# TensorE one-hot aggregation helpers restructured (group and raw-group products, further passes), with line wrapping and a constant moved elsewhere

A Trainium2 kernel in raw Bass, reviewed for correctness before it was run.

## The reference

~~~python
import numpy as np
import jax
import jax.numpy as jnp
def _softmax(x, axis=-1):
    return jax.nn.softmax(x, axis=axis)
def _gelu(x):
    return jax.nn.gelu(x, approximate=True)
def _silu(x):
    return jax.nn.silu(x)
def _sigmoid(x):
    return jax.nn.sigmoid(x)
def _layernorm(x, axis=-1, eps=1e-05):
    m = jnp.mean(x, axis=axis, keepdims=True)
    v = jnp.var(x, axis=axis, keepdims=True)
    return (x - m) / jnp.sqrt(v + eps)
def _scatter_add(tgt, idx, src, axis=0):
    return tgt.at[idx].add(src)
def _segment_sum(src, seg, n):
    return jax.ops.segment_sum(src, seg, n)
kernel_name = 'mk_gnn_preln_d1_gnn_r8_93fdd7'
def setup_inputs(seed: int=0):
    np.random.seed(seed)
    _w = jnp.asarray
    def _rec_inputs():
        import jax
        import jax.numpy as jnp
        _gk = jax.random.key(seed)
        x = -0.000202 + 1 * jax.random.normal(jax.random.fold_in(_gk, 1), (6250, 128), jnp.float32)
        _s = jax.random.randint(jax.random.fold_in(_gk, 2), (100000,), 0, 6250, jnp.int32)
        _d = jax.random.randint(jax.random.fold_in(_gk, 3), (100000,), 0, 6250, jnp.int32)
        _loop = jnp.arange(6250, dtype=jnp.int32)
        src = jnp.concatenate([_s, _d, _loop])
        dst = jnp.concatenate([_d, _s, _loop])
        _o = jnp.argsort(dst, stable=True)
        src = src[_o]
        dst = dst[_o]
        edge_type_3 = jax.random.randint(jax.random.fold_in(_gk, 12), (206250,), 0, 3, jnp.int32)
        node_type_3 = jax.random.randint(jax.random.fold_in(_gk, 13), (6250,), 0, 3, jnp.int32)
        return (x, src, dst, edge_type_3, node_type_3)
    x, src, dst, edge_type_3, node_type_3 = _rec_inputs()
    def _L0_gnn_setup():
        import jax, jax.numpy as jnp
        import numpy as np
        N_NODES = 6250
        N_EDGES = 100000
        D = 128
        T = 3
        NODE_IN = D + T * D
        key = jax.random.key(seed)
        ks = jax.random.split(key, 8)
        scale = 0.05
        return {'node_feature': jax.random.normal(ks[0], (N_NODES, D), jnp.float32), 'W_e': jax.random.normal(ks[1], (T, D, D), jnp.float32) * scale, 'b_e': jnp.zeros((T, D), jnp.float32), 'W_n': jax.random.normal(ks[2], (T, D, NODE_IN), jnp.float32) * scale, 'b_n': jnp.zeros((T, D), jnp.float32), 'edge_src': jax.random.randint(ks[3], (N_EDGES,), 0, N_NODES, jnp.int32), 'edge_dst': jax.random.randint(ks[4], (N_EDGES,), 0, N_NODES, jnp.int32), 'edge_type': jax.random.randint(ks[5], (N_EDGES,), 0, T, jnp.int32), 'node_type': jax.random.randint(ks[6], (N_NODES,), 0, T, jnp.int32)}
    _L0_gnn_all = _L0_gnn_setup()
    _L0_gnn_in = {k: v for k, v in _L0_gnn_all.items() if k in ('W_e', 'b_e', 'W_n', 'b_n')}
    del _L0_gnn_all
    return {'x': x, 'src': src, 'dst': dst, 'edge_type_3': edge_type_3, 'node_type_3': node_type_3, 'L0_gnn_W_e': _L0_gnn_in['W_e'], 'L0_gnn_b_e': _L0_gnn_in['b_e'], 'L0_gnn_W_n': _L0_gnn_in['W_n'], 'L0_gnn_b_n': _L0_gnn_in['b_n']}
def reference(x, src, dst, edge_type_3, node_type_3, L0_gnn_W_e, L0_gnn_b_e, L0_gnn_W_n, L0_gnn_b_n):
    import jax
    import jax.numpy as jnp
    def _L0_gnn_ref(node_feature, W_e, b_e, W_n, b_n, edge_src, edge_dst, edge_type, node_type):
        import jax, jax.numpy as jnp
        import numpy as np
        N_NODES = 6250
        N_EDGES = 100000
        D = 128
        T = 3
        NODE_IN = D + T * D
        N, Din = node_feature.shape
        n_types = W_e.shape[0]
        out_dim = W_e.shape[1]
        src = node_feature[edge_src]
        parts = [jax.nn.relu(node_feature)]
        for t in range(n_types):
            msg = jax.nn.relu(src @ W_e[t].T + b_e[t])
            msg = jnp.where((edge_type == t)[:, None], msg, jnp.zeros((), msg.dtype))
            parts.append(jax.ops.segment_sum(msg, edge_dst, num_segments=N))
        agg = jnp.concatenate(parts, axis=1)
        updated = jnp.zeros((N, out_dim), node_feature.dtype)
        for t in range(n_types):
            o = agg @ W_n[t].T + b_n[t]
            updated = jnp.where((node_type == t)[:, None], o, updated)
        return updated + node_feature
    h = jnp.maximum(_layernorm(x, axis=-1), 0.0)
    x = x + _L0_gnn_ref(h, L0_gnn_W_e, L0_gnn_b_e, L0_gnn_W_n, L0_gnn_b_n, src, dst, edge_type_3, node_type_3)
    return x
_drawn_inputs = setup_inputs
def setup_inputs(seed=0):
    import zlib
    import numpy as np
    out = dict(_drawn_inputs(seed))
    spreads = {'L0_gnn_b_e': (0.0, 0.1), 'L0_gnn_b_n': (0.0, 0.1)}
    factors = {}
    for name, (base, spread) in spreads.items():
        noise = np.random.default_rng([zlib.crc32(name.encode()), seed]).standard_normal(out[name].shape)
        drawn = base * np.exp(spread * noise) if base else spread * noise
        out[name] = jnp.asarray(drawn.astype(out[name].dtype))
    for name, factor in factors.items():
        out[name] = (out[name] * factor).astype(out[name].dtype)
    return out
~~~

## The kernel before

This version passed the check below.

Parts that the change does not touch are left out, as marked.

~~~python
import concourse.bass as bass
from concourse import mybir
from contextlib import ExitStack
F32 = mybir.dt.float32
I32 = mybir.dt.int32
ALU = mybir.AluOpType
ACT = mybir.ActivationFunctionType
AX_X = mybir.AxisListType.X
P = 128
T = 3
EPS = 1e-5
TPG = 4
GE = TPG * P
SLOTS = 8
WIN = 32
WC = WIN * T
PAD_TYPE = -100000
UN = 4
BF16 = mybir.dt.bfloat16
CHUNKS = (8, 24)
FAR = 1 << 20
def build(nc, x, src, dst, etype, ntype, w_e, b_e, w_n, b_n, out):
    N, D = x.shape
    E = src.shape[0]
    NB = -(-N // P)
    NF = N // P
    NR = N - NF * P
    G = -(-E // GE)
    GF = E // GE
    ER = E - GF * GE
    GB = -(-G // P)
    TD = T * D
    IT = NB - 1
    GT = IT * SLOTS
    K = G - GT
    AW = max(N + WIN, NB * P) * T
    NP = D // P + T
    MB = 64
    PB = P.bit_length() - 1
    assert 1 < K < IT - 1 and IT < MB and MB * SLOTS == GB * P
    assert GT // P == GB - 1 and GF == G - 1 and K < P
    assert SLOTS >= 2 * TPG and 4 * TPG * WC == T * NP * D
    assert D == P and NR and ER and NB % UN == 1 and GF < GB * P
    table = nc.dram_tensor("message_table", [N, TD], F32, kind="Internal").ap()
    table_rows = table.rearrange("n (t d) -> (n t) d", t=T)
    with ExitStack() as ctx:
        def sb(name, shape, dt=F32):
            return ctx.enter_context(nc.sbuf_tensor(name, shape, dt))
        def sem(name):
            return ctx.enter_context(nc.semaphore(name))
        acc = sb("acc", [P, AW])
        xb = sb("xb", [P, NB * D])
        rows = sb("rows", [P, SLOTS, TPG, D])
        raw = sb("raw", [P, K, TPG, D])
        onehot = sb("onehot", [P, 4, TPG, WC])
        onehot_raw = sb("onehot_raw", [P, TPG, WC])
        onehot_x = sb("onehot_x", [P, TPG, WC])
        iota_w = sb("iota_w", [P, WC])
        iota_p = sb("iota_p", [P, P])
        iota_c = sb("iota_c", [P, 1])
        ident = sb("ident", [P, P])
        EW = GB * GE
# ... lines 63 to 68 left out
        span = sb("span", [P, GB])
        idx = sb("idx", [P, G, TPG], I32)
        idx_raw = sb("idx_raw", [P, K, TPG], I32)
        key = sb("key", [P, G, TPG])
        idx_now = sb("idx_now", [P, SLOTS, TPG], I32)
        key_x = sb("key_x", [P, 2, TPG])
        ctrl = sb("ctrl", [1, 2, G], I32)
# ... lines 76 to 79 left out
        bound = sb("bound", [1, MB])
        spare = rows[:, :, :, :].rearrange("p s u d -> p (s u d)")
        we_raw = spare[:, 0:TD].rearrange("p (t i) -> p t i", t=T)
        be = spare[0:T, TD:2 * TD]
        be_p = spare[0:T, 2 * TD:4 * TD].rearrange("t (k o) -> t k o", k=2)
        raw_f32 = spare[0:K, 6 * TD:6 * TD + GE]
        be_h = spare[0:T, 4 * TD:4 * TD + 3 * TD // 2].bitcast(BF16).rearrange("t (k o) -> t k o", k=3)
        wn_raw = onehot[:, :, :, :].rearrange("p a u w -> p (a u w)").rearrange("p (t i) -> p t i", t=T)
        weT = sb("weT", [P, TD])
        wnT = sb("wnT", [P, NP, TD])
# ... lines 90 to 92 left out
        bn = sb("bn", [P, TD])
        nt_raw = onehot_x[:, :, :].rearrange("p u w -> p (u w)")[:, 0:P].bitcast(I32)
        nt_f = sb("nt_f", [P, P])
        ntT = sb("ntT", [P, NB])
        mask = sb("mask", [P, T, NB])
        stats = sb("stats", [P, 4, 6])
        mv = sb("mv", [P, NB, 2])
        std = sb("std", [P, NB])
# ... lines 101 to 109 left out
        hT = sb("hT", [P, 4, P])
        msg = sb("msg", [P, 4, TD])
        h_own = sb("h_own", [P, D])
        hT_own = sb("hT_own", [P, P])
        own_sum = sb("own_sum", [P, TD])
        stage = sb("stage", [P, T, P])
        psT = [ctx.enter_context(nc.psum_tensor(f"psT{i}", [P, 512], F32)) for i in range(2)]
        psM = [ctx.enter_context(nc.psum_tensor(f"psM{i}", [P, 512], F32)) for i in range(2)]
        psE = [ctx.enter_context(nc.psum_tensor(f"psE{i}", [P, 512], F32)) for i in range(4)]
        psH = [psM[0], psM[1], psE[2], psE[3]]
        edges_in = sem("edges_in")
        x_in = [sem(f"x_in{i}") for i in range(3)]
# ... lines 122 to 157 left out
        tab_out = [sem(f"tab_out{i}") for i in range(4)]
        idx_st = sem("idx_st")
        landed = [sem(f"landed{i}") for i in range(SLOTS)]
        hot_ok = sem("hot_ok")
        grp_mm = sem("grp_mm")
# ... lines 163 to 195 left out
        def later(i, first=1):
            return not isinstance(i, int) or i >= first
        def steps(eng, first, last, unroll, step):
            loops = (last - first) // unroll
            if loops > 1:
# ... lines 201 to 206 left out
        EDGE_LOADS = 3 * (GB + 1) + 1
        CUTS = (0,) + CHUNKS + (NB,)
        block = ctx.enter_context(nc.Block())
        @block.sync
        def _(sp):
# ... lines 212 to 219 left out
            for a, e0 in ((e_src, src), (e_typ, etype), (e_dst, dst)):
                for b in range(GB):
                    m, n = K if b == 0 and e0 is src else 0, min(P, GF - b * P)
                    sp.dma_start(a[m:n, b, :], e0[(b * P + m) * GE:(b * P + n) * GE]
                                 .rearrange("(r j) -> r j", j=GE)).then_inc(edges_in, 16)
# ... lines 225 to 229 left out
            with sp.Fori(0, NF // UN) as r:
                for s in range(UN):
                    sp.wait_ge(tab_msg[s], r + 1)
                    sp.dma_start(table[bass.ds(r * (UN * P) + s * P, P), :], msg[:, s, :]).then_inc(tab_out[s], 16)
            sp.wait_ge(tab_msg[0], NF // UN + 1)
            sp.dma_start(table[NF * P:N, :], msg[0:NR, 0, :]).then_inc(tab_out[0], 16)
            with sp.Fori(0, NF) as i:
                sp.wait_ge(fin_ok, i + 2)
                sp.dma_start(out[bass.ds(i * P, P), :], xb[:, blk(i)]).then_inc(fin_out, 16)
            sp.wait_ge(fin_ok, NB + 1)
            sp.dma_start(out[NF * P:N, :], xb[0:NR, blk(NF)]).then_inc(fin_out, 16)
            sp.wait_ge(fin_out, 16 * NB)
        @block.gpsimd
        def _(pool):
# ... lines 244 to 250 left out
            pool.memset(e_dst[:, GB - 1, :], FAR).then_inc(pads, 1)
            pool.iota(iota_w[:, :], [[1, WC]], base=0, channel_multiplier=0,
                      allow_small_or_imprecise_dtypes=True).then_inc(consts, 1)
            pool.wait_ge(raw_ix, 1)
            for k in range(K):
                for u in range(TPG):
                    pool.indirect_dma_start(
                        out=raw[:, k, u, :], out_offset=None, in_=x,
                        in_offset=bass.IndirectOffsetOnAxis(ap=idx_raw[:, k, u:u + 1], axis=0),
                    ).then_inc(raw_landed, 16)
            for s in range(UN):
# ... lines 262 to 264 left out
            def gather(g, s):
                if isinstance(g, int):
                    pool.wait_ge(idx_st, g + 1)
                else:
                    pool.wait_ge(idx_st, pool.snap(due, min_val=1))
                    pool.reg_add(due, due, 1)
                for u in range(TPG):
                    pool.indirect_dma_start(
                        out=rows[:, s, u, :], out_offset=None, in_=table_rows,
                        in_offset=bass.IndirectOffsetOnAxis(ap=idx_now[:, s, u:u + 1], axis=0),
                    ).then_inc(landed[s], 16)
            steps(pool, 0, GT, SLOTS, gather)
        @block.tensor
        def _(pe):
            pe.sem_inc(fin_mm, 1)
            n = [0]
            def weight(a):
                if n[0] >= 2:
                    pe.wait_ge(w_c, n[0] - 1)
                pe.transpose(psT[n[0] % 2][:, 0:P], a, ident[:, :]).then_inc(w_t, 1)
                n[0] += 1
            pe.wait_ge(ident_ok, 1)
            pe.wait_ge(raw_f, 1)
            for u in range(TPG):
                m = pe.transpose(psE[0][:, u * K:(u + 1) * K], raw_f32[:, u * P:(u + 1) * P], ident[0:K, 0:K])
            m.then_inc(raw_ft, 1)
            pe.wait_ge(we_in, 16)
# ... lines 292 to 294 left out
            def tr(i, s):
                pe.wait_ge(h_ok, i + 1)
                pe.transpose(psT[s % 2][:, 0:P], h[:, s, :], ident[:, :]).then_inc(h_t, 1)
            def mm(i, s, turn):
                if turn is not None:
                    pe.wait_ge(tab_msg[s], turn)
                pe.matmul(psH[s][:, 0:TD], ones[:, :], be_3[:, :], start=True, stop=False)
                pe.wait_ge(hT_ok, i + 1)
# ... lines 303 to 314 left out
            for b in range(GB):
                if b >= 2:
                    pe.wait_ge(idx_c, b - 1)
                elif b == 0:
                    pe.wait_ge(raw_ix, 1)
                for u in range(TPG):
                    m = pe.transpose(psE[b % 2][:, u * P:(u + 1) * P], e_idx[:, b, u * P:(u + 1) * P], ident[:, :])
                m.then_inc(idx_t, 1)
            pe.wait_ge(key_ok, 1)
            for b in range(GB):
                if b >= 2:
                    pe.wait_ge(key_c, b - 1)
                else:
                    pe.wait_ge(idx_c, GB - 1 + b)
                for u in range(TPG):
                    m = pe.transpose(psE[b % 2][:, u * P:(u + 1) * P], e_key[:, b, u * P:(u + 1) * P], ident[:, :])
                m.then_inc(key_t, 1)
            for s in (2, 3):
                pe.wait_ge(tab_msg[s], NF // UN)
            for a, q in ((lo, 2), (span, 3)):
                for b in range(GB):
                    m = pe.matmul(psE[q][0:1, b * P:(b + 1) * P], a[:, b:b + 1], ident[:, :], start=True, stop=True)
                m.then_inc(ctl_t, 1)
            pe.wait_ge(wn_in, 16)
            for t in range(T):
                for p in range(NP):
                    weight(wn_raw[:, t, p * D:(p + 1) * D])
            pe.wait_ge(types_ok, 1)
            weight(nt_f[:, :])
            pe.wait_ge(key_c, GB)
            pe.wait_ge(ctrl_ok, 1)
            pe.wait_ge(w_c, n[0])
            for s in (0, 1):
                pe.wait_ge(tab_msg[s], NF // UN)
            pe.wait_ge(tab_msg[0], NF // UN + 1)
            passes = pe.alloc_register("passes")
            pe.reg_mov(passes, 0)
            done = pe.alloc_register("done")
            pe.reg_mov(done, 0)
            def sums(g, bank, hots, parts, arrived):
                more = pe.value_load(ctrl[0:1, 1, bass.ds(g, 1)], min_val=0, max_val=N // WIN)
                arrived()
                def products(to, hot):
                    for cols, tiles in parts:
                        for u in range(TPG):
                            m = pe.matmul(to[:, cols], tiles(u), hot[:, u, cols], start=(u == 0), stop=(u == TPG - 1))
                    return m
                with pe.If(more > 0):
                    with pe.Fori(0, more) as _k:
                        pe.reg_add(passes, passes, 1)
                        pe.wait_ge(xhot_ok, pe.snap(passes, min_val=1))
                        products(psT[0], onehot_x).then_inc(x_mm, 1)
                return lambda: products(bank, hots)
            def group(g, s):
                turn = g // SLOTS + 1 if isinstance(g, int) else None
                last = sums(K + g, psE[s % 2], onehot[:, s % 4, :, :], [(slice(0, WC), lambda u: rows[:, s, u, :])],
                            lambda: pe.wait_ge(landed[s], 16 * TPG * turn if turn
                                               else (g - s) * (16 * TPG // SLOTS) + 16 * TPG))
                pe.wait_ge(hot_ok, g + 1)
                if later(g, 2):
                    pe.wait_ge(grp_add, g - 1)
                last().then_inc(grp_mm, 1)
            def raw_transpose(r):
                pe.wait_ge(raw_h, r * TPG + TPG)
                for u in range(TPG):
                    m = pe.transpose(psE[2][:, u * P:(u + 1) * P], h[:, u, :], ident[:, :])
                m.then_inc(raw_t, 1)
            def raw_multiply(r, u):
                if u == 0:
                    pe.wait_ge(raw_hT, r + 1)
                    if later(r):
                        pe.wait_ge(raw_add, r)
                if u >= 2:
                    pe.wait_ge(raw_msg, r * TPG + (u - 1))
                pe.matmul(psE[3 - u % 2][:, 0:TD], ones[:, :], be_3[:, :], start=True, stop=False)
                pe.matmul(psE[3 - u % 2][:, 0:TD], hT[:, u, :], weT[:, :], start=False, stop=True).then_inc(raw_mm, 1)
            def raw_group(r):
                last = sums(r, psE[3], onehot_raw,
                            [(slice(t, WC, T), lambda u, t=t: msg[:, u, t * D:(t + 1) * D]) for t in range(T)],
                            lambda: pe.wait_ge(raw_msg, r * TPG + TPG))
                pe.wait_ge(raw_hot, r + 1)
                last().then_inc(raw_sum, 1)
            def own_tr(i):
                pe.wait_ge(own_h, i + 1)
                pe.transpose(psT[1][:, 0:P], h_own[:, :], ident[:, :]).then_inc(own_t, 1)
            def own_mul(i):
                pe.wait_ge(own_st, i + 1)
                if later(i):
                    pe.wait_ge(own_rd, i)
                pe.matmul(psM[0][:, 0:TD], hT_own[:, :], wnT[:, 0, :], start=True, stop=True).then_inc(own_mm, 1)
            def finish(i):
                pe.wait_ge(fin_st, i + 1)
                pe.wait_ge(fin_ok, i + 1)
                for t in range(T):
                    m = pe.matmul(psM[1][:, 0:TD], stage[:, t, :], wnT[:, 1 + t, :], start=(t == 0), stop=(t == T - 1))
                m.then_inc(fin_mm, 1)
            def finish_to(end, always):
                if always:
                    with pe.Fori(pe.snap(done, min_val=0, max_val=NB - 1), end) as i:
                        finish(i)
                    return
                with pe.If(end > pe.snap(done, min_val=0, max_val=NB - 1)):
                    with pe.Fori(pe.snap(done, min_val=0, max_val=NB - 1), end) as i:
                        finish(i)
                    pe.reg_mov(done, end)
            def round_(r, with_raw):
                last = isinstance(r, int) and r == IT - 1
                for s in range(SLOTS):
                    group(r * SLOTS + s, s)
                    if s == 2:
                        own_tr(r + 1)
                    if s == 3 and with_raw:
                        raw_transpose(r)
                    if s in (5, 6) and with_raw:
                        raw_multiply(r, (s - 5) * 2)
                        raw_multiply(r, (s - 5) * 2 + 1)
                    if s == 5:
                        own_mul(r + 1)
                    if s == 7 and with_raw:
                        raw_group(r)
                    if last and s == 4:
                        finish_to(pe.value_load(upto[0:1, IT - 1:IT], min_val=0, max_val=NF), False)
                    if s == (1 if last else 7) and later(r):
                        finish_to(pe.value_load(upto[0:1, bass.ds(r - 1, 1)], min_val=0, max_val=NF), False)
            own_tr(0)
            own_mul(0)
# ... lines 441 to 448 left out
        def _(act):
# ... lines 450 to 457 left out
            def weight(o, a):
                act.wait_ge(w_t, n[0] + 1)
                act.copy(o, psT[n[0] % 2][:, 0:a]).then_inc(w_c, 1)
                n[0] += 1
            def deviations(c):
# ... lines 463 to 465 left out
            def norm_into(o, i):
                return act.activation(o, xb[:, blk(i)], ACT.Relu, scale=rstd[:, bass.ds(i, 1)],
                                      bias=nbias[:, bass.ds(i, 1)])
            def norm(i, s):
                norm_into(h[:, s, :], i).then_inc(h_ok, 1)
            def copy_t(i, s):
                act.wait_ge(h_t, i + 1)
                if later(i, 4):
                    act.wait_ge(tab_mm, i - 3)
                act.copy(hT[:, s, :], psT[s % 2][:, 0:P]).then_inc(hT_ok, 1)
            def relu(i, s):
                act.wait_ge(tab_mm, i + 1)
                if later(i, UN):
                    act.wait_ge(tab_out[s], (i - s) * (16 // UN))
                act.activation(msg[:, s, :], psH[s][:, 0:TD], ACT.Relu).then_inc(tab_msg[s], 1)
            def step(i, s):
                if not isinstance(i, int) or i + 1 < NB:
                    norm(i + 1, (s + 1) % UN)
                copy_t(i, s)
                if s % 2 == 1:
                    relu(i - 1, s - 1)
            act.wait_ge(zeroed, 2)
            quarter = -(-(AW - 3 * EW) // 4)
            def zero_acc(q):
                a, b = 3 * EW + q * quarter, min(3 * EW + (q + 1) * quarter, AW)
                act.copy(acc[:, a:b], zero[:, 0:1].to_broadcast([P, b - a])).then_inc(acc_top, 1)
            zero_acc(0)
            zero_acc(1)
            deviations(0)
            for t in range(T):
                weight(weT[:, t * D:(t + 1) * D], P)
            act.wait_ge(norm_ok, 1)
            norm(0, 0)
            a = CHUNKS[0] - 1
            for i in range(a):
                step(i, i % UN)
            deviations(1)
            act.wait_ge(norm_ok, 2)
            b = CHUNKS[1] - 1
            steps(act, a, b, UN, step)
            deviations(2)
            act.wait_ge(norm_ok, 3)
            steps(act, b, NB - 1, UN, step)
            step(NB - 1, (NB - 1) % UN)
            relu(NB - 1, (NB - 1) % UN)
            for b in range(GB):
                k = min(P, G - b * P)
                act.wait_ge(idx_t, b + 1)
                act.copy(idx[:, b * P:b * P + k, :].rearrange("p g u -> p u g"),
                         psE[b % 2][:, :].rearrange("p (u g) -> p u g", u=TPG)[:, :, 0:k]).then_inc(idx_c, 1)
            def stage_idx(g, s):
                if later(g, SLOTS):
                    act.wait_ge(grp_mm, g - (SLOTS - 1))
                act.copy(idx_now[:, s, :], idx[:, bass.ds(K + g, 1), :].rearrange("p g u -> p (g u)")).then_inc(idx_st, 1)
            act.wait_ge(idx_c, GB)
            for g in range(SLOTS):
                stage_idx(g, g)
            zero_acc(2)
            zero_acc(3)
            for t in range(T):
                for p in range(NP):
                    weight(wnT[:, p, t * D:(t + 1) * D], P)
            weight(ntT[:, :], NB)
            done = act.alloc_register("done")
            act.reg_mov(done, 0)
            def own_norm(i):
                if later(i):
                    act.wait_ge(own_add, 4 * i - 3)
                norm_into(h_own[:, :], i).then_inc(own_h, 1)
            def own_copy(i):
                act.wait_ge(own_t, i + 1)
                if later(i):
                    act.wait_ge(own_mm, i)
                act.copy(hT_own[:, :], psT[1][:, 0:P]).then_inc(own_st, 1)
            def finish(i):
                act.wait_ge(fin_mm, i + 1)
                act.copy(stage[:, :, :],
                         acc[:, bass.ds(i * (P * T), P * T)].rearrange("p (n t) -> p t n", t=T)).then_inc(fin_st, 1)
            def finish_to(end, always):
                if always:
                    with act.Fori(act.snap(done, min_val=0, max_val=NB - 1), end) as i:
                        finish(i)
                    return
                with act.If(end > act.snap(done, min_val=0, max_val=NB - 1)):
                    with act.Fori(act.snap(done, min_val=0, max_val=NB - 1), end) as i:
                        finish(i)
                    act.reg_mov(done, end)
            def raw_deviations(r):
                act.wait_ge(raw_var, r * TPG + TPG)
                act.activation(raw_std[:, :], raw_mv[:, :, 1], ACT.Sqrt, bias=eps[:, 0:1]).then_inc(raw_dev, 1)
            def raw_normalise(r):
                act.wait_ge(raw_norm, r + 1)
                for u in range(TPG):
                    act.activation(h[:, u, :], raw[:, bass.ds(r, 1), u, :].rearrange("p k d -> p (k d)"), ACT.Relu,
                                   scale=raw_rstd[:, u:u + 1], bias=raw_nbias[:, u:u + 1]).then_inc(raw_h, 1)
            def raw_copy(r):
                act.wait_ge(raw_t, r + 1)
                act.copy(hT[:, :, :], psE[2][:, :].rearrange("p (u e) -> p u e", u=TPG)).then_inc(raw_hT, 1)
            def raw_relu(r, u):
                act.wait_ge(raw_mm, r * TPG + (u + 1))
                if u == 0 and later(r):
                    act.wait_ge(raw_sum, r)
                act.activation(msg[:, u, :], psE[3 - u % 2][:, 0:TD], ACT.Relu).then_inc(raw_msg, 1)
            def round_(r, with_raw):
                last = isinstance(r, int) and r == IT - 1
                for s in range(SLOTS):
                    if not last:
                        stage_idx((r + 1) * SLOTS + s, s)
                    if s == 0:
                        own_norm(r + 1)
# ... lines 576 to 583 left out
                    if s in (4, 5) and with_raw:
                        raw_relu(r, (s - 4) * 2)
                        raw_relu(r, (s - 4) * 2 + 1)
                    if last and s == 4:
                        act.wait_ge(grp_add, GT - SLOTS // 2)
                        finish_to(act.value_load(upto[0:1, IT - 1:IT], min_val=0, max_val=NF), False)
                    if s == (1 if last else 5) and later(r):
                        act.wait_ge(grp_add, r * SLOTS)
                        if with_raw:
                            act.wait_ge(raw_add, r)
                        finish_to(act.value_load(upto[0:1, bass.ds(r - 1, 1)], min_val=0, max_val=NF), False)
            act.wait_ge(ctrl_ok, 1)
            own_norm(0)
# ... lines 597 to 609 left out
        def _(dve):
# ... lines 611 to 627 left out
            dve.tensor_copy(idx_raw[:, :, :].rearrange("p k u -> p u k"),
                            psE[0][:, 0:TPG * K].rearrange("p (u k) -> p u k", u=TPG)).then_inc(raw_ix, 1)
            for k in range(3):
                link(dve.tensor_scalar(pick[:, k:k + 1], iota_c[0:T, 0:1], float(k), None, ALU.is_equal))
# ... lines 632 to 643 left out
            dve.scalar_tensor_tensor(out=be_3[:, :], in0=be_h[:, 2, :], scalar=pick[:, 2:3], in1=be_3[:, :],
                                     op0=ALU.mult, op1=ALU.add).then_inc(bias_ok, 1)
            def sums(i):
                dve.bn_stats(stats[:, i % 4, :], xb[:, i * D:(i + 1) * D]).then_inc(stat, 1)
            def moments(i):
                dve.wait_ge(stat, i + 1)
                return dve.bn_aggr(mv[:, i, :], stats[:, i % 4, :])
            def chunk_stats(a, b):
                sums(a)
                for i in range(a, b):
                    if i + 1 < b:
                        sums(i + 1)
                    m = moments(i)
                m.then_inc(var_ok, 1)
# ... lines 658 to 663 left out
            def relu(i, s):
                dve.wait_ge(tab_mm, i + 1)
                if later(i, UN):
                    dve.wait_ge(tab_out[s], (i - s) * (16 // UN))
                dve.tensor_scalar(msg[:, s, :], psH[s][:, 0:TD], 0.0, None, ALU.max).then_inc(tab_msg[s], 1)
            for k in range(2):
                dve.wait_ge(x_in[k], 16)
                chunk_stats(CUTS[k], CUTS[k + 1])
                inverses(k)
            dve.wait_ge(x_in[2], 32)
            i, last = CUTS[2], CUTS[3]
            sums(i)
            for j in range(1, CHUNKS[1] - 4, 2):
                relu(j, j % UN)
                for _ in range(3):
                    if i < last:
                        if i + 1 < last:
                            sums(i + 1)
                        m = moments(i)
                        i += 1
                        if i == last:
                            m.then_inc(var_ok, 1)
            inverses(2)
# ... lines 687 to 703 left out
            for b in range(GB):
                dve.wait_ge(key_t, b + 1)
                n = min(P, G - b * P)
                dve.tensor_copy(key[:, b * P:b * P + n, :].rearrange("p g u -> p u g"),
                                psE[b % 2][:, :].rearrange("p (u g) -> p u g", u=TPG)[:, :, 0:n]).then_inc(key_c, 1)
            dve.wait_ge(ctl_t, 2)
            dve.tensor_scalar(ctrl[0:1, 0, :], psE[2][0:1, 0:G], float(T), None, ALU.mult)
            link(dve.tensor_reduce(ahead[:, 0, 0:IT], psE[2][0:1, K:G].rearrange("p (r s) -> p r s", s=SLOTS),
                                   AX_X, ALU.min))
            dve.tensor_tensor(ahead[:, 0, 0:K], ahead[:, 0, 0:K], psE[2][0:1, 0:K], ALU.min)
            dve.tensor_reduce(ahead[:, 0, IT:IT + 1], psE[2][0:1, G - SLOTS // 2:G], AX_X, ALU.min)
            link(dve.tensor_copy(span_i[:, :], psE[3][0:1, 0:G]))
            dve.tensor_scalar(ctrl[0:1, 1, :], span_i[:, :], WIN.bit_length() - 1, None, ALU.arith_shift_right)
            q, d = 0, 1
# ... lines 718 to 736 left out
            dve.reg_mov(done, 0)
            hot_shape = [P, TPG, WC]
            iota_b = iota_w[:, :].unsqueeze(1).to_broadcast(hot_shape)
            def keys_of(g):
                return key[:, bass.ds(g, 1), :].rearrange("p g u -> p (g u)")
            def hot(g, s):
                if later(g, 4):
                    dve.wait_ge(grp_mm, g - 3)
                dve.tensor_tensor(onehot[:, s % 4, :, :], iota_b, keys_of(K + g).unsqueeze(2).to_broadcast(hot_shape),
                                  ALU.is_equal).then_inc(hot_ok, 1)
            def add_sums(g, last_add, bank, made, count):
                more = dve.value_load(ctrl[0:1, 1, bass.ds(g, 1)], min_val=0, max_val=N // WIN)
                col = dve.value_load(ctrl[0:1, 0, bass.ds(g, 1)], min_val=0, max_val=(N - 1) * T)
                with dve.If(more > 0):
                    dve.tensor_copy(key_x[:, 0, :], keys_of(g))
                    dve.reg_mov(at, col)
                    with dve.Fori(0, more) as _k:
                        last_add()
                        dve.reg_add(passes, passes, 1)
                        n = dve.snap(passes, min_val=1)
                        dve.drain()
                        dve.tensor_scalar(key_x[:, 1, :], key_x[:, 0, :], float(WC), None, ALU.subtract).then_inc(xkey, 1)
                        dve.wait_ge(xkey, n)
                        dve.tensor_copy(key_x[:, 0, :], key_x[:, 1, :])
                        dve.tensor_tensor(onehot_x[:, :, :], iota_b, key_x[:, 1, :].unsqueeze(2).to_broadcast(hot_shape),
                                          ALU.is_equal).then_inc(xhot_ok, 1)
                        dve.wait_ge(x_mm, n)
                        dve.reg_add(at, at, WC)
                        there = acc[:, bass.ds(dve.snap(at, min_val=0, max_val=AW - WC), WC)]
                        dve.tensor_tensor(there, psT[0][:, 0:WC], there, ALU.add).then_inc(x_add, 1)
                        dve.wait_ge(x_add, n)
                last_add()
                dve.wait_ge(made, count)
                there = acc[:, bass.ds(col, WC)]
                return dve.tensor_tensor(there, bank[:, 0:WC], there, ALU.add)
            def add(g, s, raw_before):
                def last_add():
                    if later(g):
                        dve.wait_ge(grp_add, g)
                    if raw_before is not None:
                        dve.wait_ge(raw_add, raw_before)
                add_sums(K + g, last_add, psE[s % 2], grp_mm, g + 1).then_inc(grp_add, 1)
            def raw_moments(r):
                for u in range(TPG):
                    dve.bn_stats(stats[:, u, :], raw[:, bass.ds(r, 1), u, :].rearrange("p k d -> p (k d)")).then_inc(raw_stat, 1)
                dve.wait_ge(raw_stat, r * TPG + TPG)
                dve.tensor_tensor(onehot_raw[:, :, :], iota_b, keys_of(r).unsqueeze(2).to_broadcast(hot_shape),
                                  ALU.is_equal).then_inc(raw_hot, 1)
                for u in range(TPG):
                    dve.bn_aggr(raw_mv[:, u, :], stats[:, u, :]).then_inc(raw_var, 1)
            def raw_inverses(r):
                dve.wait_ge(raw_dev, r + 1)
                dve.reciprocal(raw_rstd[:, :], raw_std[:, :]).then_inc(raw_inv, 1)
                dve.wait_ge(raw_inv, r + 1)
                dve.scalar_tensor_tensor(out=raw_nbias[:, :], in0=raw_mv[:, :, 0], scalar=-1.0, in1=raw_rstd[:, :],
                                         op0=ALU.mult, op1=ALU.mult).then_inc(raw_norm, 1)
            def raw_add_sums(r):
                add_sums(r, lambda: dve.wait_ge(grp_add, (r + 1) * SLOTS), psE[3], raw_sum, r + 1).then_inc(raw_add, 1)
            def own(i):
                dve.wait_ge(own_h, i + 1)
                dve.tensor_tensor(xb[:, blk(i)], xb[:, blk(i)], h_own[:, :], ALU.add).then_inc(own_add, 1)
                dve.wait_ge(own_mm, i + 1)
                dve.tensor_tensor(own_sum[:, :], psM[0][:, 0:TD], bn[:, :], ALU.add).then_inc(own_rd, 1)
                dve.wait_ge(own_rd, i + 1)
                for t in range(T):
                    dve.wait_ge(own_add, 4 * i + (t + 1))
                    dve.scalar_tensor_tensor(
                        out=xb[:, blk(i)], in0=own_sum[:, t * D:(t + 1) * D], scalar=mask[:, t, bass.ds(i, 1)],
                        in1=xb[:, blk(i)], op0=ALU.mult, op1=ALU.add).then_inc(own_add, 1)
            def finish(i):
                dve.wait_ge(own_add, 4 * i + 4)
                dve.wait_ge(fin_mm, i + 2)
                for t in range(T):
                    dve.scalar_tensor_tensor(
                        out=xb[:, blk(i)], in0=psM[1][:, t * D:(t + 1) * D], scalar=mask[:, t, bass.ds(i, 1)],
                        in1=xb[:, blk(i)], op0=ALU.mult, op1=ALU.add).then_inc(fin_part if t < T - 1 else fin_ok, 1)
                    if t < T - 1:
                        dve.wait_ge(fin_part, (T - 1) * i + (t + 1))
            def finish_to(end, always):
                if always:
                    with dve.Fori(dve.snap(done, min_val=0, max_val=NB - 1), end) as i:
                        finish(i)
                    return
                with dve.If(end > dve.snap(done, min_val=0, max_val=NB - 1)):
                    with dve.Fori(dve.snap(done, min_val=0, max_val=NB - 1), end) as i:
                        finish(i)
                    dve.reg_mov(done, end)
            def round_(r, with_raw):
                last = isinstance(r, int) and r == IT - 1
                for s in range(SLOTS):
                    if not last or s < SLOTS - 1:
                        hot(r * SLOTS + (s + 1), (s + 1) % SLOTS)
                    add(r * SLOTS + s, s, r if s == 0 and with_raw and later(r) else None)
                    if s == 0 and with_raw:
                        raw_moments(r)
# ... lines 832 to 835 left out
                    if s == 7 and with_raw:
                        raw_add_sums(r)
                    if last and s == 4:
                        finish_to(dve.value_load(upto[0:1, IT - 1:IT], min_val=0, max_val=NF), False)
                    if s == (1 if last else 7) and later(r):
                        finish_to(dve.value_load(upto[0:1, bass.ds(r - 1, 1)], min_val=0, max_val=NF), False)
            hot(0, 0)
            own(0)
            dve.wait_ge(raw_landed, 16 * TPG * K)
# ... lines 845 to 852 left out
_INS = ["x", "src", "dst", "edge_type_3", "node_type_3", "L0_gnn_W_e", "L0_gnn_b_e", "L0_gnn_W_n", "L0_gnn_b_n"]
def kernel(**inputs):
    import numpy as _np
    import concourse.bacc as _bacc
    from concourse import mybir as _mybir
    from concourse.bass_utils import run_bass_kernel_spmd as _run
    nc = _bacc.Bacc("TRN2", target_bir_lowering=False, num_devices=1)
    arrays, args = {}, []
    for name in _INS:
        a = _np.ascontiguousarray(inputs[name])
        arrays[f"in_{name}_dram"] = a
        args.append(nc.dram_tensor(f"in_{name}_dram", a.shape, _mybir.dt.from_np(a.dtype), kind="ExternalInput").ap())
    shape = _np.shape(inputs["x"])
    out = nc.dram_tensor("out_dram", shape, _mybir.dt.float32, kind="ExternalOutput").ap()
    build(nc, *args, out)
    r = _run(nc, [arrays], core_ids=[0])
    return r.results[0]["out_dram"]
~~~

## The change

The TensorE helper `sums` took a bank, a one-hot, a list of parts and a callback that waits for the data, and returned a closure for the last product. The change splits it into two plain helpers: `products`, which issues the matmuls, and `further_passes`, which handles groups whose destinations span more than one window. `group` and `raw_group` then state their waits in straight order: data arrival, further passes, one-hot and bank ready, final product. The rest is tidying: `BF16` moves beside the other dtypes and two long lines are wrapped.

~~~diff
--- before.py
+++ after.py
@@ -2,8 +2,9 @@
 from concourse import mybir
 from contextlib import ExitStack
 F32 = mybir.dt.float32
 I32 = mybir.dt.int32
+BF16 = mybir.dt.bfloat16
 ALU = mybir.AluOpType
 ACT = mybir.ActivationFunctionType
 AX_X = mybir.AxisListType.X
 P = 128
@@ -15,9 +16,8 @@
 WIN = 32
 WC = WIN * T
 PAD_TYPE = -100000
 UN = 4
-BF16 = mybir.dt.bfloat16
 CHUNKS = (8, 24)
 FAR = 1 << 20
 def build(nc, x, src, dst, etype, ntype, w_e, b_e, w_n, b_n, out):
     N, D = x.shape
@@ -350,31 +350,29 @@
             passes = pe.alloc_register("passes")
             pe.reg_mov(passes, 0)
             done = pe.alloc_register("done")
             pe.reg_mov(done, 0)
-            def sums(g, bank, hots, parts, arrived):
+            def products(bank, hot, parts):
+                for cols, tile in parts:
+                    for u in range(TPG):
+                        m = pe.matmul(bank[:, cols], tile(u), hot[:, u, cols], start=(u == 0), stop=(u == TPG - 1))
+                return m
+            def further_passes(g, parts):
                 more = pe.value_load(ctrl[0:1, 1, bass.ds(g, 1)], min_val=0, max_val=N // WIN)
-                arrived()
-                def products(to, hot):
-                    for cols, tiles in parts:
-                        for u in range(TPG):
-                            m = pe.matmul(to[:, cols], tiles(u), hot[:, u, cols], start=(u == 0), stop=(u == TPG - 1))
-                    return m
                 with pe.If(more > 0):
                     with pe.Fori(0, more) as _k:
                         pe.reg_add(passes, passes, 1)
                         pe.wait_ge(xhot_ok, pe.snap(passes, min_val=1))
-                        products(psT[0], onehot_x).then_inc(x_mm, 1)
-                return lambda: products(bank, hots)
+                        products(psT[0], onehot_x, parts).then_inc(x_mm, 1)
             def group(g, s):
+                parts = [(slice(0, WC), lambda u: rows[:, s, u, :])]
                 turn = g // SLOTS + 1 if isinstance(g, int) else None
-                last = sums(K + g, psE[s % 2], onehot[:, s % 4, :, :], [(slice(0, WC), lambda u: rows[:, s, u, :])],
-                            lambda: pe.wait_ge(landed[s], 16 * TPG * turn if turn
-                                               else (g - s) * (16 * TPG // SLOTS) + 16 * TPG))
+                pe.wait_ge(landed[s], 16 * TPG * turn if turn else (g - s) * (16 * TPG // SLOTS) + 16 * TPG)
+                further_passes(K + g, parts)
                 pe.wait_ge(hot_ok, g + 1)
                 if later(g, 2):
                     pe.wait_ge(grp_add, g - 1)
-                last().then_inc(grp_mm, 1)
+                products(psE[s % 2], onehot[:, s % 4, :, :], parts).then_inc(grp_mm, 1)
             def raw_transpose(r):
                 pe.wait_ge(raw_h, r * TPG + TPG)
                 for u in range(TPG):
                     m = pe.transpose(psE[2][:, u * P:(u + 1) * P], h[:, u, :], ident[:, :])
@@ -388,13 +386,13 @@
                     pe.wait_ge(raw_msg, r * TPG + (u - 1))
                 pe.matmul(psE[3 - u % 2][:, 0:TD], ones[:, :], be_3[:, :], start=True, stop=False)
                 pe.matmul(psE[3 - u % 2][:, 0:TD], hT[:, u, :], weT[:, :], start=False, stop=True).then_inc(raw_mm, 1)
             def raw_group(r):
-                last = sums(r, psE[3], onehot_raw,
-                            [(slice(t, WC, T), lambda u, t=t: msg[:, u, t * D:(t + 1) * D]) for t in range(T)],
-                            lambda: pe.wait_ge(raw_msg, r * TPG + TPG))
+                parts = [(slice(t, WC, T), lambda u, t=t: msg[:, u, t * D:(t + 1) * D]) for t in range(T)]
+                pe.wait_ge(raw_msg, r * TPG + TPG)
+                further_passes(r, parts)
                 pe.wait_ge(raw_hot, r + 1)
-                last().then_inc(raw_sum, 1)
+                products(psE[3], onehot_raw, parts).then_inc(raw_sum, 1)
             def own_tr(i):
                 pe.wait_ge(own_h, i + 1)
                 pe.transpose(psT[1][:, 0:P], h_own[:, :], ident[:, :]).then_inc(own_t, 1)
             def own_mul(i):
@@ -515,9 +513,10 @@
                          psE[b % 2][:, :].rearrange("p (u g) -> p u g", u=TPG)[:, :, 0:k]).then_inc(idx_c, 1)
             def stage_idx(g, s):
                 if later(g, SLOTS):
                     act.wait_ge(grp_mm, g - (SLOTS - 1))
-                act.copy(idx_now[:, s, :], idx[:, bass.ds(K + g, 1), :].rearrange("p g u -> p (g u)")).then_inc(idx_st, 1)
+                act.copy(idx_now[:, s, :],
+                         idx[:, bass.ds(K + g, 1), :].rearrange("p g u -> p (g u)")).then_inc(idx_st, 1)
             act.wait_ge(idx_c, GB)
             for g in range(SLOTS):
                 stage_idx(g, g)
             zero_acc(2)
@@ -777,9 +776,10 @@
                         dve.wait_ge(raw_add, raw_before)
                 add_sums(K + g, last_add, psE[s % 2], grp_mm, g + 1).then_inc(grp_add, 1)
             def raw_moments(r):
                 for u in range(TPG):
-                    dve.bn_stats(stats[:, u, :], raw[:, bass.ds(r, 1), u, :].rearrange("p k d -> p (k d)")).then_inc(raw_stat, 1)
+                    dve.bn_stats(stats[:, u, :],
+                                 raw[:, bass.ds(r, 1), u, :].rearrange("p k d -> p (k d)")).then_inc(raw_stat, 1)
                 dve.wait_ge(raw_stat, r * TPG + TPG)
                 dve.tensor_tensor(onehot_raw[:, :, :], iota_b, keys_of(r).unsqueeze(2).to_broadcast(hot_shape),
                                   ALU.is_equal).then_inc(raw_hot, 1)
                 for u in range(TPG):
~~~

## The check

The check is the build for the chip, then a run in the instruction-level simulator with its race detector on. The run must end, and the outputs must be finite and agree with the reference within bounds. The ways it can end:

A. it passes
B. a data race: two accesses to the same memory (SBUF, PSUM or DRAM) that nothing orders, a PSUM bank conflict among them
C. a semaphore race: a wait that different increments can meet, or an increment or clear that is not ordered with a wait and can change what the wait sees
D. deadlock or hang: instructions wait on each other for ever, whether the build finds the cycle, the simulator stops, or the run times out
E. NaN or inf turns up in an output or on the way
F. wrong values: finite, but they differ from the reference by more than the check allows
G. a read of memory that was never written or still holds another tile's data, or an access out of bounds
H. the build refuses the kernel: no space, an operand or instruction that the hardware rules do not allow, or a check of the builder such as low-precision accumulation
I. the chip stops the program with an error

## The review, before the run

Sizes: N = 6250, E = 206250, so NB = 49, G = 403, IT = 48, GT = 384, K = 19, GB = 4.

**Order of instructions on TensorE.** The old `sums` ran `value_load`, then `arrived()`, then the `If`, and the caller ran the product afterwards. The new order is the arrival wait, `value_load`, `If`, the `hot_ok` (or `raw_hot`) and `grp_add` waits, then the product. Only the load and the arrival wait have changed places. This place deserves the least trust, because it is the only difference in the emitted stream.

**`ctrl`.** The load reads `ctrl[0:1, 1, g]`. TensorE passes `pe.wait_ge(ctrl_ok, 1)` before any group. The visible writes of `ctrl` are VectorE's setup ones, so loading later cannot read a different value. The bound `max_val=N // WIN` = 195 is unchanged.

**`landed[s]`.** Each gather makes four DMAs of 16, so 64 per turn. For a register g = 8r + s the wait is `(g - s) * (16 * TPG // SLOTS) + 16 * TPG` = 64r + 64. For an integer g it is 64·(r + 1), the same number. The conditional expression still groups the same way without its lambda. The slot's next gather needs `idx_st`. ScalarE's `stage_idx` raises that only after `grp_mm` reaches g + 1 for the group that last used the slot, so two turns never share the count in flight.

**`rows` and `msg`.** Both the further passes and the last product read them after the arrival wait, as before. `raw_group` waits for `raw_msg` = 4r + 4 first, which also puts ScalarE's reads of `psE[3]` ahead of the final product into that bank.

**Further passes.** TensorE counts `passes` and waits on `xhot_ok`; VectorE counts its own `passes` and waits on `x_mm`. Both visit groups as 8r..8r+7 and then raw group r. Both take the trip count from the same `ctrl` element: K + g for a group, r for a raw group. One `x_mm` per trip remains, because `.then_inc(x_mm, 1)` sits on the last matmul returned by `products`.

`psT[0]` is rewritten only after the next `xhot_ok`, which VectorE issues after its `x_add` wait. The own-row transpose uses `psT[1]`.

**Deadlock.** VectorE can sit in `add_sums` waiting for `x_mm`. TensorE then needs `landed[s]` (from GpSimd and ScalarE), the register load and `xhot_ok`. The `hot_ok` and `grp_add` waits still come after the further passes, so no new edge closes a cycle.

**Banks `psE[0]`, `psE[1]`.** The `grp_add` ≥ g − 1 wait still precedes the product, so VectorE has drained group g − 2. `grp_mm` still rises once per group.

**Accumulation flags.** The raw parts use columns `slice(t, WC, T)` in one bank. Per the Trainium skill's PSUM page, a starting matmul clears accumulate bits over the bank, not data. Each part finishes its four u steps before the next part starts, and the columns are disjoint. The loop nest is the same as before.

**Python binding.** `lambda u: rows[:, s, u, :]` closes over the argument of `group`, and the raw lambda binds `t=t`. `parts` is a list, so it can be walked twice. All three calls to `products` pass bank, hot and parts in that order. VectorE's `sums(i)` is a separate local function. No visible TensorE caller of the old helper remains; the omitted lines after `own_mul(0)` are marked as untouched and stand where the rounds are driven.

**Remaining edits.** `BF16` is still defined before `build` uses it. The wrapped `act.copy` and `dve.bn_stats` keep their arguments and increments. No shape, dtype, buffer or arithmetic changes, so numerics and memory coverage match the version that passed. Register pressure should not grow, since the arrival wait's expression is now evaluated before `more` is live.

Chances: A 96%, B 1%, C 0.5%, D 1%, E 0.2%, F 0.5%, G 0.3%, H 0.4%, I 0.1%.

Forecast: A

## The result

The version passed the check.

## Which parts matter

Each of these was run through the same check:

- the change without its part at lines 519 to 781 (from `act.copy(idx_now[:, s, :], idx[:, bass.ds(K + g, 1), :].rearrange("p g`) of the kernel before: passed the check

## Why

**What changed.** On TensorE the old `sums` loaded `more`, called `arrived()`, opened the `If`, and left the last product to the caller. The new code waits for arrival, calls `further_passes`, waits for the one-hot (and, in `group`, the bank), then calls `products`. Only the register load and the arrival wait have changed places. `pe.wait_ge(ctrl_ok, 1)` stands before all rounds and no printed code writes `ctrl` after its setup, so the load reads the same value in either place.

The run without the part at lines 519 to 781 also passed. That part only wraps the `act.copy` and `dve.bn_stats` calls, so the outcome does not hang on it. The TensorE helpers were not run apart from the moved `BF16`.

**`rows[:, s]`, gather before matmul.** The new `pe.wait_ge(landed[s], ...)` asks for 64 per turn: four DMAs of 16. It stands before `further_passes(K + g, parts)`, whose matmuls also read `rows`. Had the wait slipped below that call, the extra matmuls would have had `xhot_ok` before them but no wait for this turn's gather. VectorE raises `xhot_ok` without looking at `landed`, so gather and matmul would be unordered (not run).

**`rows[:, s]`, matmul before the next gather.** ScalarE's `stage_idx` waits for `grp_mm` at g + 1 before it releases the slot of group g. That increment is on the last product, after the further passes. With the two calls swapped, the slot could be overwritten while a further pass still read it. `msg` has the same guard through `raw_sum` (not run).

**Further-pass handshake.** TensorE waits on `xhot_ok` with its own `passes`; VectorE waits on `x_mm` with its own. Both take the trip count from the same `ctrl` element. `products` returns the last matmul, so each trip gives one `x_mm`, even for the twelve matmuls of a raw group. An increment on every matmul would have let VectorE read `psT[0]` early (not run).

**Banks.** In `group`, `pe.wait_ge(grp_add, g - 1)` still precedes the product, so VectorE has read group g − 2 out of the same bank. In `raw_group`, `raw_msg` at 4r + 4 means that ScalarE has finished reading `psE[3]`. In each part of `products`, all four `u` steps finish before the next part starts, and the parts use disjoint columns, so a later start does not harm a finished sum.

**Python binding.** The raw lambda keeps `t=t`. Without it all three parts would read the columns of t = 2, which gives wrong values. `parts` is a list and is walked twice; a generator would be empty at the second call, and `return m` would fail in the build (neither was run).

**Not settled.** There are 206250 edges over 6250 nodes, 33 per node, so a group of 512 edges sorted by destination covers about 16 nodes against a window of 32. If `span`, whose code is left out, is that node range, `more` is 0 for nearly every group and perhaps for all. The pass then says little about the body of `further_passes`; that body rests on reading.

## On a chip

The pass shows no chip run and no timing: the arrival wait now stands before the register load, so the load no longer overlaps the wait, and the cost of this was not measured. By the Trainium skill's page on DMA, when several DMAs in flight share a semaphore, a wait for less than the full count of all in flight can pass before an earlier one has landed. By the code, the 64 per turn, with `grp_mm` holding back the next turn, meets that.

## The review in hindsight

The forecast was right. The step that decided it was comparing the emitted order of the two versions: "Only the load and the arrival wait have changed places." After that it remained to show that `ctrl` is fixed by then, and the review did so with `ctrl_ok`. Its count for `landed[s]`, 64r + 64 by either formula, agrees with the code.

One real gap: the section on further passes checks the counters but never asks how often the branch is taken. With 33 edges per node and 512 edges per group, the destinations span about 16 nodes, under `WIN = 32`, so the inputs may seldom or never enter it. That does not alter the forecast, but a pass is weaker evidence for that body than the review lets a reader think.

The deadlock paragraph is right that the `hot_ok` and `grp_add` waits stay after the further passes. The position is not critical, though: VectorE issues `hot(g)` and `add(g - 2)` before it reaches `add(g)`, so those waits could be met earlier too.

## What to carry to other kernels

When a helper that returns a closure is split into plain calls, write out the emitted instruction order of both versions and examine first what changed places, then whether each call keeps its operands, counts and increments. For every buffer that the moved reads touch, check that the arrival wait still precedes the first read and that the releasing increment is still attached to the last one, or to a later instruction that completes after it. Then estimate from the input sizes whether each data-dependent branch is entered, since a pass says little about a branch that never runs.
